# A change to a kernel

A Trainium2 kernel in raw Bass. Each change is traced through the code before it is run; then its result is given, and at the end why.

## The inputs

From the reference program:

~~~python
kernel_name = 'mk_decoder_preln_d1_seqx_r4_13fee8'
~~~

The reference program's inputs, by name, type and shape:

~~~text
x: float32 [16, 128, 256]
ctx_1024: float32 [16, 128, 256]
L0_attn_Wqkv: float32 [256, 1536]
L0_attn_Wout: float32 [512, 256]
L0_xattn_w_q: float32 [1024, 256]
L0_xattn_w_k: float32 [1024, 256]
L0_xattn_w_v: float32 [1024, 256]
L0_xattn_w_o: float32 [256, 1024]
L0_ffn_W_fc: float32 [1024, 256]
L0_ffn_ln_w: float32 [1024]
L0_ffn_ln_b: float32 [1024]
L0_ffn_W_proj: float32 [256, 1024]
~~~

## The kernel

This version passes the check below. Parts that the changes do not touch are left out, as marked.

~~~python
from contextlib import ExitStack
import concourse.bass as bass
from concourse import mybir
F32 = mybir.dt.float32
F32R = mybir.dt.float32r
BF16 = mybir.dt.bfloat16
ALU = mybir.AluOpType
ACT = mybir.ActivationFunctionType
AX_X = mybir.AxisListType.X
P = 128
B, T, D = 16, 128, 256
NB = 2
G = B // NB
# ... lines 14 to 45 left out
class Phase:
    def __init__(self, sem, norm, tag, units, tiles=0):
# ... lines 48 to 54 left out
        self.xn_ready = sem(tag + "_xn_ready")
        self.lnt_done = sem(tag + "_lnt_done")
        self.ln_half = sem(tag + "_ln_half")
# ... lines 58 to 61 left out
        self.resid_done = sem(tag + "_resid_done")
class AttentionPhase(Phase):
    def __init__(self, sem, norm, tag, units, tiles):
# ... lines 65 to 75 left out
        self.v_ready = sem(tag + "_v_ready")
        self.W = tiles // 2
    def products(self, w):
        raise NotImplementedError
    def blocks_of(self, b):
        return max(w for w in range(self.W) if any(p[0] == b for p in self.products(w))) + 1
    def pair_heads(self, buf, w):
        raise NotImplementedError
class SelfPhase(AttentionPhase):
# ... lines 85 to 88 left out
    def products(self, w):
        return [(b, TH * q + 2 * w + h, h, 2 * b + q, 2 * b + q) for b in range(NB) for q in range(2) for h in range(2)]
    def pair_heads(self, buf, w):
        return buf[:, :, w:4:2, :]
# ... lines 93 to 96 left out
class CrossPhase(AttentionPhase):
# ... lines 98 to 104 left out
    def products(self, w):
        return [(w // 2, 2 * (4 * (w % 2) + s) + h, h, s, s) for s in range(TH) for h in range(2)]
    def pair_heads(self, buf, w):
        return buf[:, w // 2, 4 * (w % 2):4 * (w % 2) + 4, :]
# ... lines 109 to 126 left out
def decoder_program(nc, x_d, ctxT_d, wqkv_d, wout_d, wx_d, wfcT_d, wprojT_d, lnw_d, lnb_d, const_d, out_d):
    with ExitStack() as ctx:
# ... lines 129 to 196 left out
        vB = sb("vB", [P, NB, I2], at=r_v)
# ... lines 198 to 235 left out
        bh_ready, bl_ready, cb_summed, cb_ready = (sem(n) for n in ("bh_ready", "bl_ready", "cb_summed", "cb_ready"))
# ... lines 237 to 239 left out
        A = SelfPhase(sem, norm_x, "a", 6, T1)
        X = CrossPhase(sem, norm_x, "b", 12, T2)
        C = FfnPhase(sem, norm_f, "c", 4)
        Z = FfnPhase(sem, norm_f, "z", 4)
        def bcast(ap, n):
            return ap.unsqueeze(2).to_broadcast([P, ap.shape[1], n])
        def f32(ap):
            return ap.bitcast(F32)
        def qk_bank(n, c):
            p, s = ps_p, ps_s
            early = {0: (s[0], s[1], ps_t[0], p[0]), 1: (p[1], ps_o, p[0], p[1]), 2: (p[1], p[0], s[0], p[1])}
            return early.get(n, (p[1], p[1], p[0], p[1]))[c] if isinstance(n, int) else (p[1], p[1], p[0], p[1])[c]
        def v_bank(n, b):
            early = {0: (ps_t[1], ps_o), 1: (ps_s[0], ps_s[1])}
            return early.get(n, ps_p)[b] if isinstance(n, int) else ps_p[b]
        late = [ps_x, ps_t[0]]
        z_bank = [ps_t[1], ps_x]
        def g_of(m, b):
            return gz[b] if isinstance(m, int) and m == G - 1 else g[b]
        def wait_if(engine, semaphore, value):
            if not isinstance(value, int) or value > 0:
                engine.wait_ge(semaphore, value)
        block = ctx.enter_context(nc.Block())
        @block.sync
        def _(sp):
            x_v = x_d.rearrange("(b t) d -> t b d", t=T)
            w1_v = wqkv_d.rearrange("(c p) n -> p c n", p=P)
            def w1_load(k):
                sp.dma_start(w1raw[:, :, W1_COLS[k]], w1_v[:, :, W1_COLS[k]]).then_inc(ld_w1[k], 16)
            sp.dma_start(x_sb[:, 0:NB, :], x_v[:, 0:NB, :]).then_inc(ld_x0, 16)
            w1_load(0)
            sp.dma_start(const[:, :, :], const_d[:, 0:3 * P].rearrange("p (k n) -> p k n", k=3)).then_inc(ld_c, 16)
            w1_load(1)
            w1_load(2)
            sp.dma_start(x_sb[:, NB:2 * NB, :], x_v[:, NB:2 * NB, :]).then_inc(ld_x1, 16)
            w1_load(3)
            sp.dma_start(mask_raw[:, :, :], const_d[:, 3 * P:].rearrange("p (k n) -> p k n", k=2)).then_inc(ld_m, 16)
            sp.dma_start(woraw[:, :, :], wout_d.rearrange("(c p) n -> p c n", p=P)).then_inc(ld_wo, 16)
            sp.dma_start(x_sb[:, 2 * NB:B, :], x_v[:, 2 * NB:B, :]).then_inc(ld_xr, 16)
            ctx_v = ctxT_d.rearrange("(c p) n -> p c n", p=P)
            def ctx_load(n):
                wait_if(sp, X.cl_ready, n)
                sp.dma_start(craw[:, :, :], ctx_v[:, :, bass.ds(n * GT, GT)]).then_inc(ld_ctx, 16)
            def w2_load(i):
                wait_if(sp, w2_ready, i)
                sp.dma_start(stage[:, :], wx_d[bass.ds(i, 1), :, :].rearrange("a p n -> p (a n)")).then_inc(ld_w2, 16)
            w2_load(0)
            ctx_load(0)
            sp.dma_start(lnw_bc[:, :], lnw_d.partition_broadcast(P)).then_inc(ld_ln, 16)
            sp.dma_start(lnb_col[:, :], lnb_d).then_inc(ld_ln, 16)
            with sp.Fori(1, WP) as i:
                w2_load(i)
            ctx_load(1)
            sp.wait_ge(A.out_ready, NB * G)
            sp.dma_start(fraw[:, 0, :].rearrange("p (c n) -> p c n", c=DC),
                         wfcT_d.rearrange("(c p) n -> p c n", p=P)).then_inc(ld_f, 16)
            sp.dma_start(fraw[:, 1, :].rearrange("p (c n) -> p c n", c=FC),
                         wprojT_d.rearrange("(c p) n -> p c n", p=P)).then_inc(ld_f, 16)
            with sp.Fori(2, G) as n:
                ctx_load(n)
            out_v = out_d.rearrange("(b t) d -> t b d", t=T)
            with sp.Fori(0, G - 1) as i:
                sp.wait_ge(C.resid_done, i + 1)
                sp.dma_start(out_v[:, bass.ds(NB * i, NB), :], x_sb[:, bass.ds(NB * i, NB), :]).then_inc(st_out, 16)
            for b in range(NB):
                row = NB * (G - 1) + b
                sp.wait_ge(Z.resid_done, NB + b + 1)
                sp.dma_start(out_v[:, row:row + 1, :], x_sb[:, row:row + 1, :]).then_inc(st_out, 16)
            sp.wait_ge(st_out, 16 * (G - 1 + NB))
        @block.tensor
        def _(pe):
            mm = nc.tensor.matmul
            xh, xl, fh, fl = norm_x.xh, norm_x.xl, norm_f.xh, norm_f.xl
            def product(out, lh, ll, rh, rl, first, last):
                mm(out, lh, rh, start=first, stop=False)
                mm(out, lh, rl, start=False, stop=False)
                return mm(out, ll, rh, start=False, stop=last)
            def ln_transposes(ph, n):
                pe.wait_ge(ph.xn_ready, n + 1)
                for b in range(NB):
                    for c in range(DC):
                        last = nc.tensor.transpose(ps_x[:, c * GT + b * T:c * GT + (b + 1) * T],
                                                   ph.norm.xn[:, b, c * P:(c + 1) * P], ident)
                last.then_inc(ph.lnt_done, 1)
            def av_waits(ph, i, w):
                pe.wait_ge(ph.pt_ready, 2 * (i * ph.W + w + 1))
                wait_if(pe, ph.ol_ready, i * ph.W + w)
# ... lines 327 to 337 stand in the diff
                last.then_inc(ph.av_done, 1)
            def tr_with_ln(ph, i, w, ln, n, count):
                def block(r, c):
                    rows, j, h = slice(HD * r, HD * r + HD), c // TH, c % TH
                    return nc.tensor.transpose(ps_t[r][:, c * HD:(c + 1) * HD],
                                               prob[rows, (2 * w + j) % 4, h * P:(h + 1) * P], ident[rows, rows])
                def ln_block(r, k):
                    rows, b, c = slice(HD * r, HD * r + HD), k // DC, k % DC
                    at = c * GT + b * T + HD * r
                    return nc.tensor.transpose(ps_x[:, at:at + HD], ln.norm.xn[rows, b, c * P:(c + 1) * P],
                                               ident[rows, rows])
                for k in range(12):
                    if k < 4:
                        low = ln_block(0, k)
                        if k == 3:
                            low.then_inc(ln.ln_half, 1)
                    else:
                        low = block(0, k - 4)
                        if k == 11:
                            low.then_inc(ph.transposed, 1)
                    if k == 8:
                        pe.wait_ge(ln.ln_half, count)
                    high = block(1, k) if k < 8 else ln_block(1, k - 8)
                high.then_inc(ln.lnt_done, 1)
            def tr(ph, i, w):
                for j in range(2):
                    for h in range(TH):
                        c = j * TH + h
                        for r in range(2):
                            rows = slice(HD * r, HD * r + HD)
                            last = nc.tensor.transpose(ps_t[r][:, c * HD:(c + 1) * HD],
                                                       prob[rows, (2 * w + j) % 4, h * P:(h + 1) * P],
                                                       ident[rows, rows])
                last.then_inc(ph.transposed, 1)
            def project_out(ph, i, b, wh, wl, nj, bank):
                pe.wait_ge(ph.ol_ready, i * ph.W + ph.blocks_of(b))
                for j in range(nj):
                    last = product(bank[:, b * D:(b + 1) * D], oh[:, b, j, :], ol[:, b, j, :], wh(j), wl(j),
                                   j == 0, j == nj - 1)
                last.then_inc(ph.out_ready, 1)
            def a_qk(n, c, slot):
                xh, xl = norm_x.halves[slot]
                pe.wait_ge(A.xl_ready, n + 1)
                for ab in range(2):
                    col = (2 * c + ab) * P
                    for d in range(DC):
                        last = product(qk_bank(n, c)[:, ab * GT:(ab + 1) * GT], w1h[:, d, col:col + P],
                                       w1l[:, d, col:col + P], xh[:, d, :], xl[:, d, :], d == 0, d == DC - 1)
                last.then_inc(A.pj_ready, 1)
            def a_qk_first():
                xh, xl = norm_x.halves[0]
                bank = qk_bank(0, 0)
                pe.wait_ge(A.xh_ready, 1)
                for ab in range(2):
                    for d in range(DC):
                        out, cols = bank[:, ab * GT:(ab + 1) * GT], slice(ab * P, ab * P + P)
                        mm(out, w1h[:, d, cols], xh[:, d, :], start=ab == 0 and d == 0, stop=False)
                        mm(out, w1l[:, d, cols], xh[:, d, :], start=False, stop=False)
                pe.wait_ge(A.xl_ready, 1)
                for ab in range(2):
                    for d in range(DC):
                        out, cols = bank[:, ab * GT:(ab + 1) * GT], slice(ab * P, ab * P + P)
                        last = mm(out, w1h[:, d, cols], xl[:, d, :], start=False, stop=ab == 1 and d == DC - 1)
                last.then_inc(A.pj_ready, 1)
            def a_v(n, b, slot):
                xh, xl = norm_x.halves[slot]
                for d in range(DC):
                    last = product(v_bank(n, b)[:, :], xh[:, d, b * T:(b + 1) * T], xl[:, d, b * T:(b + 1) * T],
                                   w1h[:, d, 2 * I1:], w1l[:, d, 2 * I1:], d == 0, d == DC - 1)
                last.then_inc(A.pj_ready, 1)
            def a_s(i):
                pe.wait_ge(A.rotated, 4 * i + 4)
                wait_if(pe, A.masked, i * T1)
                pe.wait_ge(A.v_ready, NB * i + (1 if i > 1 else 2))
                for b in range(NB):
                    for q in range(2):
                        cols = slice((2 * b + q) * P, (2 * b + q + 1) * P)
                        for ab in range(2):
                            for h in range(TH):
                                r = slice(32 * h, 32 * h + 32)
                                last = mm(ps_a[h][:, cols], ropec[r, 2 * q + 1, ab, b * T:(b + 1) * T],
                                          ropec[r, 2 * q, ab, b * T:(b + 1) * T], start=ab == 0, stop=ab == 1)
                last.then_inc(A.s_ready, 1)
            def a_out(i, bank):
                for b in range(NB):
                    project_out(A, i, b, lambda j: woh[:, j, :], lambda j: wol[:, j, :], I1 // P, bank)
            def wx(k, piece, lo, hi):
                return w2[:, k, piece, lo:hi]
            def b_pairs(n, c, base, src_h, src_l, freed, per_group, count, between):
                wait_if(pe, freed, n * per_group + count)
                if between is not None:
                    pe.wait_ge(between[0], between[1] + c % 2)
                for s in range(2):
                    col = (2 * c + s) * P
                    for d in range(DC):
                        last = product(ps_p[c % 2][:, s * GT:(s + 1) * GT], wx(0, base + d, col, col + P),
                                       wx(1, base + d, col, col + P), src_h[:, d, :], src_l[:, d, :],
                                       d == 0, d == DC - 1)
                last.then_inc(X.pj_ready, 1)
            def b_q(n, c, between=None):
                pe.wait_ge(X.xl_ready, n + 1)
                freed = [(X.v_ready, 4, -1), (X.v_ready, 4, 0), (X.ka_ready, 1, 1), (X.kd_ready, 3, 1)][c]
                b_pairs(n, c, 0, xh, xl, *freed, between)
            def b_k(n, c):
                pe.wait_ge(X.cl_ready, n + 1)
                b_pairs(n, c, 2, ch, cl, X.q_ready, 4, c + 1, None)
            def b_v(n, b, s, between=None):
                freed, per_group, count = (X.v_ready, 4, s + 1) if b else (X.kd_ready, 3, s + 2)
                pe.wait_ge(freed, n * per_group + count)
# ... lines 447 to 472 left out
            def c_fc(m, b, freed, count, banks=ps_p):
# ... lines 474 to 477 left out
                for s in range(2):
                    pe.wait_ge(freed, count + s)
# ... lines 480 to 484 left out
            def c_tr_half(m, b, s, freed, count, banks=ps_p):
# ... lines 486 to 489 left out
                pe.wait_ge(freed, count)
# ... lines 491 to 494 left out
            def c_tr(m, b, *freed, banks=ps_p):
                for s in range(2):
                    c_tr_half(m, b, s, *freed[s], banks=banks)
            def c_tr_waits(m, b, freed, count):
                pe.wait_ge(C.gn_ready, NB * m + b + 1)
                pe.wait_ge(freed, count)
# ... lines 501 to 520 left out
            ln_transposes(A, 0)
# ... lines 522 to 529 left out
            ln_transposes(A, 1)
# ... lines 531 to 535 left out
            pe.wait_ge(A.v_ready, 2)
# ... lines 537 to 546 left out
            ln_transposes(A, 2)
            tr_waits(A, 0, 0)
# ... lines 549 to 553 left out
            av(A, 0, 0, vA[:, 0, :, :])
            tr_waits(A, 0, 1)
# ... lines 556 to 564 left out
            tr_waits(A, 1, 0)
            av(A, 0, 1, vA[:, 0, :, :])
# ... lines 567 to 570 left out
            ln_transposes(A, 3)
            pe.wait_ge(A.roped, 8 + 4)
            a_v(2, 1, 0)
            def a_step(i, par, m):
                n = i + 1
                av_waits(A, i - 1, 0)
                av(A, i - 1, 0, vA[:, 1 - par, :, :])
                pe.wait_ge(A.xl_ready, n + 1)
                a_s(i)
                tr_waits(A, i - 1, 1)
                tr(A, i - 1, 1)
                pe.wait_ge(A.v_ready, NB * i + 2)
                a_qk(n, 0, 1 - par)
                pe.wait_ge(A.masked, T1 * i + 1)
                a_out(i - 2, ps_p[0])
                pe.wait_ge(A.roped, 4 * n + 1)
                a_qk(n, 1, 1 - par)
                pe.wait_ge(A.resid_done, i - 1)
                a_qk(n, 2, 1 - par)
                av_waits(A, i - 1, 1)
                tr_waits(A, i, 0)
                av(A, i - 1, 1, vA[:, 1 - par, :, :])
                tr(A, i, 0)
                pe.wait_ge(A.roped, 4 * n + 2)
                a_qk(n, 3, 1 - par)
                pe.wait_ge(A.roped, 4 * n + 3)
                a_v(n, 0, 1 - par)
                pe.wait_ge(A.masked, T1 * i + T1)
                if m is None:
                    ln_transposes(X, 0)
                else:
                    ln_transposes(A, m)
                pe.wait_ge(A.roped, 4 * n + 4)
                a_v(n, 1, 1 - par)
            pe.wait_ge(wo_ready, 1)
            for i in range(2, G - 2):
                a_step(i, i % 2, i + 2)
            a_step(G - 2, 0, None)
            i = G - 1
            av_waits(A, i - 1, 0)
            av(A, i - 1, 0, vA[:, 0, :, :])
            pe.wait_ge(X.xl_ready, 1)
            a_s(i)
            tr_waits(A, i - 1, 1)
            tr(A, i - 1, 1)
            pe.wait_ge(A.v_ready, NB * G)
            a_out(i - 2, ps_p[1])
            pe.wait_ge(w2_ready, 4)
            pe.wait_ge(A.masked, T1 * i + 1)
            b_q(0, 0)
            pe.wait_ge(A.resid_done, i - 1)
            b_q(0, 1)
            b_k(0, 0)
            b_k(0, 1)
            av_waits(A, i - 1, 1)
            tr_waits(A, i, 0)
            av(A, i - 1, 1, vA[:, 0, :, :])
            tr(A, i, 0)
            b_q(0, 2)
            b_q(0, 3)
            pe.wait_ge(A.masked, T1 * G)
            a_out(i - 1, ps_x)
            av_waits(A, i, 0)
            tr_waits(A, i, 1)
            av(A, i, 0, vA[:, 1, :, :])
            tr(A, i, 1)
            b_s(0, 0)
            b_k(0, 2)
            b_k(0, 3)
            av_waits(A, i, 1)
            av(A, i, 1, vA[:, 1, :, :])
            b_s(0, 1)
            pe.wait_ge(w2_ready, 6)
            b_v(0, 0, 0)
            b_v(0, 0, 1)
            pe.wait_ge(A.resid_done, G - 1)
            a_out(i, ps_x)
            def gamma_total():
                pe.wait_ge(abs_summed, 4)
                pe.wait_ge(ones_ready, 1)
                pe.wait_ge(X.masked, T2 + 6)
                mm(ps_s[0][:, 0:4], ones_t[:, :], asum[:, :], start=True, stop=True).then_inc(gam_summed, 1)
            def bias_row():
                pe.wait_ge(bl_ready, 1)
                pe.wait_ge(tern_ready, 4)
                pe.wait_ge(X.resid_done, NB + 1)
                for j in range(FC):
                    mm(ps_x[:, 0:D], bh[:, j, :], wpj[:, j, :], start=j == 0, stop=False)
                    last = mm(ps_x[:, 0:D], bl[:, j, :], wpj[:, j, :], start=False, stop=j == FC - 1)
                last.then_inc(cb_summed, 1)
# ... lines 661 to 683 stand in the diff
                late_ln = start or isinstance(m, int) and m == 1
                if late_ln:
                    b_group(i, 0)
                else:
                    b_group(i, 0, ln=X, n=n, ln_freed=(X.resid_done, NB * i - 1))
                b_s(i, 2)
# ... lines 690 to 705 stand in the diff
                if not start:
                    pe.wait_ge(X.xl_ready, n + 1)
                    b_out(i - 1, 1)
                for c in range(2):
                    b_q(n, c, (C.hl_ready, 4 * mo + 1) if mo is not None else None)
                for c in range(2):
                    b_k(n, c)
                if m is not None:
                    b_group(i, 2, ln=C, n=m, ln_freed=(X.resid_done, NB * i))
                else:
                    b_group(i, 2)
                b_s(n, 0)
                for c in range(2, 4):
                    b_q(n, c)
                for c in range(2, 4):
                    b_k(n, c)
                if mo is None:
                    b_group(i, 3)
                else:
                    b_group(i, 3, mo, X.kd_ready, 3 * n + 3)
                b_s(n, 1)
                if mo is not None:
                    pe.wait_ge(C.xl_ready, m + 1)
                    c_out(mo, 0, ps_x)
                if m is not None:
                    if isinstance(m, int) and m == 0:
                        pe.wait_ge(tern_ready, 2)
                    if mo is not None:
                        c_fc(m, 0, C.hl_ready, 4 * mo + 3)
                    else:
                        c_fc(m, 0, X.kd_ready, 3 * n + 2)
                if mo is not None:
                    c_out(mo, 1, ps_x)
                if mo is not None:
                    c_fc(m, 1, C.g_ready, 4 * m + 1)
                    pe.wait_ge(C.resid_done, mo + 1)
                elif m is not None:
                    pe.wait_ge(C.xl_ready, m + 1)
                else:
                    pe.wait_ge(X.xl_ready, n + 1)
                    pe.wait_ge(w2_ready, WP)
                b_out(i, 0)
                if mo is None and m is not None:
                    c_fc(m, 1, C.g_ready, 4 * m + 1)
                for s in range(2):
                    b_v(n, 0, s, (C.g_ready, 4 * m + 3) if m is not None else None)
            b_step(0, 1, None, None)
            b_step(1, 2, 0, None)
            bias_row()
            b_step(2, 3, 1, 0)
            for i in range(3, G - 1):
                b_step(i, i + 1, i - 1, i - 2)
            i, z, m, mo = G - 1, G - 1, G - 2, G - 3
            def z_ln(b):
                pe.wait_ge(Z.xn_ready, b + 1)
                if b:
                    pe.wait_ge(Z.xl_ready, b)
                for c in range(DC):
                    last = nc.tensor.transpose(ps_t[0][:, c * GT + b * T:c * GT + (b + 1) * T],
                                               norm_f.xn[:, b, c * P:(c + 1) * P], ident)
                last.then_inc(Z.lnt_done, 1)
            b_group(i, 0)
            b_s(i, 2)
            b_v(i, 1, 0)
            pe.wait_ge(X.resid_done, NB * i - 1)
            b_out(i - 1, 1)
            b_v(i, 1, 1)
# ... lines 773 to 779 stand in the diff
            b_out(i, 0)
            av_waits(X, i, 3)
            av(X, i, 3, vB)
            c_fc(m, 1, C.hl_ready, 4 * mo + 3)
            z_ln(0)
            pe.wait_ge(Z.resid_done, 1)
            b_out(i, 1)
            c_fc(z, 0, C.g_ready, 4 * m + 1, ps_s)
            c_tr(m, 0, (C.g_ready, 4 * m + 3), (C.g_ready, 4 * m + 4))
            z_ln(1)
            c_out(mo, 0, ps_t[1])
            c_fc(z, 1, C.g_ready, 4 * z + 1, ps_s)
            c_tr(m, 1, (Z.resid_done, 2), (Z.xl_ready, 2), banks=late)
            c_out(mo, 1, ps_t[1])
            c_out(m, 0, ps_o)
            c_tr(z, 0, (C.hl_ready, 4 * m + 1), (C.hl_ready, 4 * m + 2))
            c_out(m, 1, ps_o)
            c_tr(z, 1, (C.g_ready, 4 * z + 3), (C.g_ready, 4 * z + 4), banks=ps_s)
            pe.wait_ge(C.resid_done, mo + 1)
            c_out(z, 0, z_bank[0])
            c_out(z, 1, z_bank[1])
        @block.scalar
        def _(act):
            def copy(out, in_):
                return nc.scalar.activation(out, in_, ACT.Copy)
            def a_hi(n, slot):
                act.wait_ge(A.lnt_done, n + 1)
                if not (isinstance(n, int) and n < 2):
                    act.wait_ge(A.pj_ready, (n - 1) * A.U)
                copy(norm_x.halves[slot][0][:, :, :], ps_x[:, :].rearrange("p (c n) -> p c n", c=DC)).then_inc(A.xh_ready, 1)
            def x_hi(ph, n):
                act.wait_ge(ph.lnt_done, n + 1)
                wait_if(act, ph.pj_ready, n * ph.U)
                copy(ph.norm.xh[:, :, :], ps_x[:, :].rearrange("p (c n) -> p c n", c=DC)).then_inc(ph.xh_ready, 1)
            def exp(ph, i, t):
                act.wait_ge(ph.masked, i * ph.T + t + 1)
                for h in range(TH):
                    p = prob[:, t % 4, h * P:(h + 1) * P]
                    last = nc.scalar.activation(p, p, ACT.Exp, bias=mx[:, t % 4, h:h + 1], scale=-1.0,
                                                accum_out=sm[:, t % 4, h:h + 1])
                last.then_inc(ph.exped, 1)
            def pt_copy(ph, i, w):
                act.wait_ge(ph.transposed, i * ph.W + w + 1)
                wait_if(act, ph.av_done, i * ph.W + w)
                for r in range(2):
                    both = probT[:, :, :].rearrange("p j (h q) -> p (j h) q", h=TH)
                    copy(both[:, :, HD * r:HD * r + HD], ps_t[r][:, :].rearrange("p (c q) -> p c q", q=HD)
                         ).then_inc(ph.pt_ready, 1)
            def o_hi(ph, i, w):
                act.wait_ge(ph.av_done, i * ph.W + w + 1)
                wait_if(act, ph.out_ready, NB * i - (1 if ph is X and w < 2 else 0))
                copy(ph.pair_heads(oh, w), ph.pair_bank(ps_o)).then_inc(ph.oh_ready, 1)
            def a_v(n, b, par):
                act.wait_ge(A.pj_ready, n * A.U + 4 + b + 1)
                if not (isinstance(n, int) and n < 2):
                    act.wait_ge(A.av_done, (n - 1) * A.W)
                copy(vA[:, par, b, :], v_bank(n, b)[:, :]).then_inc(A.v_ready, 1)
            def table_for(func):
                nc.scalar.activation(warm[:, :], neghalf[:, 0:1], func)
            def w2_split_hi(p):
                act.wait_ge(ld_w2, 16 * (p + 1))
                copy(w2[:, 0, bass.ds(p, 1), :].rearrange("p a n -> p (a n)"), stage[:, :]).then_inc(w2_hi, 1)
            def w1_split_hi(k):
                act.wait_ge(ld_w1[k], 16)
                cols = W1_COLS[k]
                copy(w1h[:, :, cols], w1raw[:, :, cols]).then_inc(w1h_ready, 1)
            def masks_out(k, m):
                copy(m[:, :, :], mask_raw[:, k, :].unsqueeze(1).to_broadcast([P, TH, P])).then_inc(masks_ready, 1)
            w1_split_hi(0)
            act.wait_ge(ld_c, 16)
            nc.scalar.activation(cs_q[:, :, :], const[:, 0:2, :], ACT.Copy, scale=SCALE).then_inc(masks_ready, 1)
            w1_split_hi(1)
            a_hi(0, 0)
            w1_split_hi(2)
            w1_split_hi(3)
            act.wait_ge(ld_m, 16)
            masks_out(0, mask_w)
            masks_out(1, mask_c)
            act.wait_ge(ld_wo, 16)
            copy(woh[:, :, :], woraw[:, :, :]).then_inc(woh_done, 1)
# ... lines 860 to 877 left out
            def a_step(i, par, m):
# ... lines 879 to 895 left out
                if m is None:
                    ctx_hi(0)
                    act.wait_ge(A.pj_ready, A.U * (G - 1))
                    x_hi(X, 0)
# ... lines 900 to 909 left out
            def b_v(n, b, s):
# ... lines 911 to 915 left out
                copy(vB[:, b, s * 512:(s + 1) * 512], ps_p[s][:, :]).then_inc(X.v_ready, 1)
# ... lines 917 to 953 left out
                wait_if(act, abs_summed, k)
                nc.scalar.activation(stage[:, :], fraw[:, k // 2, k % 2 * F:(k % 2 + 1) * F], ACT.Abs,
                                     accum_out=asum[:, k:k + 1]).then_inc(abs_summed, 1)
            def c_gelu(m, b, banks=ps_p):
                for s in range(2):
                    act.wait_ge(C.pj_ready, m * C.U + 2 * b + s + 1)
                    if not (isinstance(m, int) and m in (0, G - 1)):
                        act.wait_ge(C.gt_ready, 2 * (NB * (m - 1) + b + 1))
                    nc.scalar.activation(g_of(m, b)[:, s * 512:(s + 1) * 512], banks[s][:, :], ACT.Gelu
                                         ).then_inc(C.g_ready, 1)
            def c_hi(m, b, banks=ps_p):
                if not (isinstance(m, int) and m == 0):
                    act.wait_ge(C.out_ready, NB * (m - 1) + b + 1)
                for s in range(2):
                    act.wait_ge(C.gt_ready, 2 * (NB * m + b) + s + 1)
                    copy(hTh[:, b, 4 * s:4 * s + 4, :], banks[s][:, :].rearrange("p (j n) -> p j n", j=4)
                         ).then_inc(C.hh_ready, 1)
            def c_hi_64(m, b):
                if not (isinstance(m, int) and m == 0):
                    act.wait_ge(C.out_ready, NB * (m - 1) + b + 1)
                act.wait_ge(C.gt_ready, 2 * (NB * m + b) + 2)
                for r in range(2):
                    copy(hTh[:, b, :, r * HD:(r + 1) * HD], ps_p[r][:, :].rearrange("p (j n) -> p j n", j=FC)
                         ).then_inc(C.hh_ready, 1)
            def z_hi(b):
                act.wait_ge(Z.lnt_done, b + 1)
                act.wait_ge(C.pj_ready, (G - 2) * C.U + 2 * (b + 1))
                copy(norm_f.xh[:, :, b * T:(b + 1) * T],
                     ps_t[0][:, :].rearrange("p (c n) -> p c n", c=DC)[:, :, b * T:(b + 1) * T]
                     ).then_inc(Z.xh_ready, 1)
            def b_first():
                pt_copy(X, 0, 0)
                b_v(0, 1, 0)
                exp(X, 0, 4)
                b_v(0, 1, 1)
                x_hi(X, 1)
                exp(X, 0, 5)
                ctx_hi(1)
                o_hi(X, 0, 0)
                pt_copy(X, 0, 1)
                b_q(1, 0)
                b_q(1, 1)
                exp(X, 0, 6)
                exp(X, 0, 7)
                b_k(1, 0)
                o_hi(X, 0, 1)
                pt_copy(X, 0, 2)
                b_q(1, 2)
                exp(X, 1, 0)
                b_q(1, 3)
                exp(X, 1, 1)
                act.wait_ge(w2_ready, WP)
                abs_sum(0)
                o_hi(X, 0, 2)
                pt_copy(X, 0, 3)
                abs_sum(1)
                exp(X, 1, 2)
                b_v(1, 0, 0)
                exp(X, 1, 3)
                b_v(1, 0, 1)
                abs_sum(2)
                abs_sum(3)
            def b_step(i, n, m, mo):
                o_hi(X, i - 1, 3)
                pt_copy(X, i, 0)
                exp(X, i, 4)
                b_v(i, 1, 0)
                b_v(i, 1, 1)
                if n is not None:
                    x_hi(X, n)
                    ctx_hi(n)
                if mo is not None:
                    c_hi_64(mo, 0)
                exp(X, i, 5)
                o_hi(X, i, 0)
                pt_copy(X, i, 1)
                exp(X, i, 6)
                if n is not None:
                    b_q(n, 0)
                    b_q(n, 1)
# ... lines 1034 to 1042 stand in the diff
                    b_q(n, 3)
                    exp(X, n, 1)
                if mo is not None:
                    c_hi_64(mo, 1)
                o_hi(X, i, 2)
                pt_copy(X, i, 3)
                if n is not None:
                    exp(X, n, 2)
                table_for(ACT.Gelu)
                c_gelu(m, 0)
                c_gelu(m, 1)
                table_for(ACT.Exp)
                if n is not None:
                    exp(X, n, 3)
                    b_v(n, 0, 0)
                    b_v(n, 0, 1)
            b_first()
            b_step(1, 2, 0, None)
            act.wait_ge(cb_summed, 1)
            copy(cb[:, :], ps_x[:, 0:D]).then_inc(cb_ready, 1)
            b_step(2, 3, 1, 0)
            with act.Fori(3, G - 1) as i:
                b_step(i, i + 1, i - 1, i - 2)
            i, z, m, mo = G - 1, G - 1, G - 2, G - 3
            o_hi(X, i - 1, 3)
            pt_copy(X, i, 0)
            b_v(i, 1, 0)
            exp(X, i, 4)
            b_v(i, 1, 1)
            exp(X, i, 5)
            o_hi(X, i, 0)
            pt_copy(X, i, 1)
            c_hi(mo, 0)
            x_hi(C, m)
            exp(X, i, 6)
            exp(X, i, 7)
            o_hi(X, i, 1)
            pt_copy(X, i, 2)
            table_for(ACT.Gelu)
            c_gelu(m, 0, ps_s)
            o_hi(X, i, 2)
            pt_copy(X, i, 3)
            c_hi(mo, 1)
            o_hi(X, i, 3)
            c_gelu(m, 1)
            z_hi(0)
            c_gelu(z, 0, ps_s)
            z_hi(1)
            c_hi(m, 0)
            c_gelu(z, 1, ps_s)
            c_hi(m, 1, late)
            c_hi(z, 0)
            c_hi(z, 1, ps_s)
        @block.vector
        def _(dve):
            tt = nc.vector.tensor_tensor
            def x_row(b):
                return x_sb[:, b, :] if isinstance(b, int) else x_sb[:, bass.ds(b, 1), :].rearrange("p a d -> p (a d)")
            def x_stats(ph, n):
                for b in range(NB):
                    last = nc.vector.bn_stats(ph.norm.stats[:, b, :], x_row(n * NB + b))
                last.then_inc(ph.stats_done, 1)
                dve.wait_ge(ph.stats_done, n + 1)
                nc.vector.memset(scratch[:, :], 0.0)
                for b in range(NB):
                    last = nc.vector.bn_aggr(ph.norm.mv[:, b, :], ph.norm.stats[:, b, :])
                last.then_inc(ph.aggr_done, 1)
                dve.wait_ge(ph.aggr_done, n + 1)
                nc.vector.tensor_scalar(ph.norm.vareps[:, :], ph.norm.mv[:, :, 1], LN_EPS, None, ALU.add
                                        ).then_inc(ph.vareps_done, 1)
            def x_norm(ph, n):
                dve.wait_ge(ph.rstd_ready, n + 1)
                wait_if(dve, ph.lnt_done, n)
                for b in range(NB):
                    last = nc.vector.tensor_scalar(ph.norm.xn[:, b, :], x_row(n * NB + b), ph.norm.mv[:, b, 0:1],
                                                   ph.norm.rstd[:, b:b + 1], ALU.subtract, ALU.mult)
                last.then_inc(ph.xn_ready, 1)
            def a_lo(n, slot):
                dve.wait_ge(A.xh_ready, n + 1)
                xh, xl = norm_x.halves[slot]
# ... lines 1123 to 1145 left out
            def resid(ph, i, bank):
                dve.wait_ge(ph.out_ready, NB * i + NB)
                xs = x_sb[:, bass.ds(NB * i, NB), :]
                tt(xs, bank[:, :].rearrange("p (b d) -> p b d", b=NB), xs, ALU.add).then_inc(ph.resid_done, 1)
# ... lines 1150 to 1325 left out
            def b_resid(i, b):
                dve.wait_ge(X.out_ready, NB * i + b + 1)
                row = x_row(NB * i + b)
                tt(row, ps_x[:, b * D:(b + 1) * D], row, ALU.add).then_inc(X.resid_done, 1)
# ... lines 1330 to 1332 left out
            def b_step(i, n, n2, m, mo):
# ... lines 1334 to 1352 left out
                if not start:
                    b_resid(i - 1, 1)
                    dve.wait_ge(X.resid_done, NB * (m + 1))
# ... lines 1356 to 1411 left out
            def z_resid(b):
                dve.wait_ge(X.out_ready, NB * z + b + 1)
                row = x_row(NB * z + b)
                tt(row, ps_x[:, b * D:(b + 1) * D], row, ALU.add).then_inc(Z.resid_done, 1)
            def z_stats(b):
                dve.wait_ge(Z.resid_done, b + 1)
# ... lines 1418 to 1423 left out
            def z_norm(b):
                dve.wait_ge(Z.rstd_ready, b + 1)
                dve.wait_ge(C.lnt_done, z)
                nc.vector.tensor_scalar(norm_f.xn[:, b, :], x_row(NB * z + b), norm_f.mv[:, b, 0:1],
                                        norm_f.rstd[:, b:b + 1], ALU.subtract, ALU.mult).then_inc(Z.xn_ready, 1)
# ... lines 1429 to 1436 left out
            def z_out(b):
# ... lines 1438 to 1440 left out
                tt(row, z_bank[b][:, b * D:(b + 1) * D], row, ALU.add).then_inc(Z.resid_done, 1)
# ... lines 1442 to 1447 left out
            dve.wait_ge(X.resid_done, NB * (m + 1))
# ... lines 1449 to 1491 left out
        def _(pool):
# ... lines 1493 to 1541 left out
            def a_step(i, m):
# ... lines 1543 to 1545 left out
                elif not (isinstance(i, int) and i == 1):
# ... lines 1547 to 1576 left out
            def add_bias_row(m):
                pool.wait_ge(C.xn_ready, m + 1)
                xs = x_sb[:, bass.ds(NB * m, NB), :]
                tt(xs, xs, cb[:, :].unsqueeze(1).to_broadcast([P, NB, D]), ALU.add).then_inc(C.cb_added, 1)
            def b_step(i, n, n2, m, mo):
# ... lines 1582 to 1589 left out
                if m is not None:
                    x_rstd(C, m)
                    pool.wait_ge(C.xn_ready, m + 1)
# ... lines 1593 to 1610 left out
            pool.wait_ge(cb_ready, 1)
# ... lines 1612 to 1619 left out
            def z_bias(b):
                pool.wait_ge(Z.xn_ready, b + 1)
# ... lines 1622 to 1625 left out
            pool.wait_ge(C.xn_ready, m + 1)
# ... lines 1627 to 1681 left out
~~~

## The check

Each version is built for the chip and then run in the instruction-level simulator with its race detector on. The run must end, and the outputs must be finite and agree with the reference within bounds. A version can fail by a data race, a semaphore race, a deadlock, NaN or inf, wrong values, a read of memory that it has not written, or a refusal by the build. The simulator fills memory that was never written with NaN and refuses most reads of bytes that still belong to an earlier tile.

## Change 1, to the kernel above

~~~diff
--- before.py
+++ after.py
@@ -327,11 +327,8 @@
             def tr_waits(ph, i, w):
                 pe.wait_ge(ph.normed, i * ph.T + 2 * w + 2)
                 wait_if(pe, ph.pt_ready, 2 * (i * ph.W + w))
-            def av(ph, i, w, v, next_waits=None):
-                products = ph.products(w)
-                for k, (b, head, buf, h, col) in enumerate(products):
-                    if next_waits is not None and k == len(products) - 2:
-                        next_waits()
+            def av(ph, i, w, v):
+                for b, head, buf, h, col in ph.products(w):
                     half = slice(HD * (head % 2), HD * (head % 2) + HD)
                     last = mm(ps_o[half, col * P:(col + 1) * P], v[:, b, head * HD:(head + 1) * HD],
                               probT[:, buf, h * P:(h + 1) * P], start=True, stop=True)
@@ -661,23 +658,18 @@
             def b_group(i, w, mo=None, freed=None, count=None, ln=None, n=None, ln_freed=None):
                 pi, pw = (i, w - 1) if w else (i - 1, 3)
                 first = isinstance(i, int) and i == 0 and w == 0
-                def transposes_wait():
-                    tr_waits(X, i, w)
-                    if mo is not None:
-                        c_tr_waits(mo, w // 2, freed, count)
-                    if ln is not None:
-                        pe.wait_ge(*ln_freed)
-                        pe.wait_ge(ln.xn_ready, n + 1)
-                if first:
-                    transposes_wait()
-                else:
+                if not first:
                     av_waits(X, pi, pw)
-                    av(X, pi, pw, vB, transposes_wait)
+                    av(X, pi, pw, vB)
+                tr_waits(X, i, w)
                 if ln is not None:
+                    pe.wait_ge(*ln_freed)
+                    pe.wait_ge(ln.xn_ready, n + 1)
                     tr_with_ln(X, i, w, ln, n, n if ln is X else n + 1)
                 else:
                     tr(X, i, w)
                 if mo is not None:
+                    c_tr_waits(mo, w // 2, freed, count)
                     c_tr_64(mo, w // 2)
             def b_step(i, n, m, mo):
                 start = m is None
@@ -690,16 +682,18 @@
                 b_v(i, 1, 0)
                 b_v(i, 1, 1)
                 if start:
-                    b_group(i, 1, ln=X, n=n, ln_freed=(A.resid_done, G))
+                    pe.wait_ge(A.resid_done, G)
+                    ln_transposes(X, n)
                 elif late_ln:
                     pe.wait_ge(X.resid_done, NB * i - 1)
-                    b_group(i, 1, mo, X.v_ready, 4 * i + 4, X, n, (cb_ready, 1))
+                    pe.wait_ge(cb_ready, 1)
+                    ln_transposes(X, n)
+                elif mo is None:
+                    gamma_total()
+                if mo is None:
+                    b_group(i, 1)
                 else:
-                    if mo is None:
-                        gamma_total()
-                        b_group(i, 1)
-                    else:
-                        b_group(i, 1, mo, X.v_ready, 4 * i + 4)
+                    b_group(i, 1, mo, X.v_ready, 4 * i + 4)
                 if isinstance(m, int) and m == 0:
                     pe.wait_ge(thr_step, 1)
                 b_s(i, 3)
@@ -773,7 +767,9 @@
             b_group(i, 1)
             b_s(i, 3)
             c_tr(mo, 0, (X.v_ready, 4 * i + 3), (X.v_ready, 4 * i + 4))
-            b_group(i, 2, ln=C, n=m, ln_freed=(X.resid_done, NB * i))
+            pe.wait_ge(X.resid_done, NB * i)
+            ln_transposes(C, m)
+            b_group(i, 2)
             c_fc(m, 0, X.masked, T2 * G - 1, ps_s)
             c_tr(mo, 1, (C.hl_ready, 4 * mo + 1), (C.hl_ready, 4 * mo + 2))
             b_group(i, 3)
@@ -1034,9 +1030,9 @@
                 exp(X, i, 7)
                 if n is not None:
                     b_k(n, 0)
-                x_hi(C, m)
                 o_hi(X, i, 1)
                 pt_copy(X, i, 2)
+                x_hi(C, m)
                 if n is not None:
                     b_q(n, 2)
                     exp(X, n, 0)
~~~

### Trace

1. The diff, hunk by hunk.
 - `av`: the `next_waits` hook is removed. The same matmuls go to `ps_o` from `v` and `probT`.
 - `b_group`: the waits of `transposes_wait` now stand after `av`. The `c_tr_waits` call moves to just before `c_tr_64`. The call `tr_with_ln(X, i, w, ln, n, n if ln is X else n + 1)` is a context line and keeps its count.
 - `b_step` on PE: for `start` and for the other `late_ln` case, `b_group(i, 1, ..., X, n, ...)` becomes `ln_transposes(X, n)` followed by a `b_group(i, 1, ...)` without `ln`. This touches `ps_x`, `X.xn_ready`, `X.lnt_done` and `X.ln_half`. `gamma_total()` moves into an `elif`.
 - PE tail: `b_group(i, 2, ln=C, ...)` becomes `ln_transposes(C, m)` plus `b_group(i, 2)`. This touches `ps_x`, `C.lnt_done` and `C.ln_half`.
 - ACT `b_step`: `x_hi(C, m)` moves from before `o_hi(X, i, 1)` to after `pt_copy(X, i, 2)`.

2. The `av` and `b_group` waits. Before, `tr_waits` ran ahead of the last two matmuls of `av`; now it runs after all of them. Could the wait need something that only comes later? `tr_waits(X, i, w)` needs `normed` from the vector or pool side and `pt_ready >= 2*(4i+w)`, which is produced by `pt_copy` of the preceding block. `av_waits(X, pi, pw)` already asks for `pt_ready >= 2*(4*pi+pw+1)`, the same number: for i=0, w=1 both are 2. The `pt_ready` part of the wait is met by the time `av` starts. Moving `tr_waits` later loses no ordering for the transposes, since it still precedes `tr`.

3. `c_tr_waits` now stands after `tr(X, i, w)`, directly ahead of `c_tr_64`. The transposes of `tr` write `ps_t[r]`, while in ACT `c_hi_64` the results of `c_tr_64` are read from `ps_p[r]`. The C wait guards only the C transposes by that reading; the body of `c_tr_64` is left out. The first use is in `b_step(2, 3, 1, 0)`, where `mo` is 0.

4. PE `b_step(0, 1, None, None)`. `start` is true, so `late_ln` is true and `b_group(0, 0)` runs with `first` true: no `av`, then `tr_waits` and `tr`. Then come `b_s(0, 2)`, `b_v(0, 1, 0)` and `b_v(0, 1, 1)`. Now `pe.wait_ge(A.resid_done, G)` (G = 8) and `ln_transposes(X, 1)` run. The latter waits for `X.xn_ready >= 2`, writes `ps_x` and ends with `last.then_inc(ph.lnt_done, 1)`, giving `X.lnt_done` = 2.
 Is `ps_x` free? Its last user was `a_out(i, ps_x)` for i = 7, and `resid` for that group raises `A.resid_done` to 8 after its read. The wait closes it.

5. ACT in `b_first`: does it keep pace with that order? The order is `pt_copy(X, 0, 0)`, `b_v(0,1,0)`, `exp 4`, `b_v(0,1,1)`, `x_hi(X, 1)`. `x_hi` waits for `X.lnt_done >= 2`, which now arrives earlier, and `X.pj_ready >= 12`. The 4 q, 4 k and 4 v products of group 0 give exactly 12, all issued by then. After that `o_hi(X, 0, 0)` waits for `av_done >= 1`, which comes from `b_group(0, 1)`. No cycle appears here.

6. The removed call carried another increment. Old `b_group(0, 1, ln=X, n=1, ...)` ran `tr_with_ln`, which holds `low.then_inc(ln.ln_half, 1)` at k = 3 and `pe.wait_ge(ln.ln_half, count)` at k = 8, with count = n = 1. So the old sequence for X was: n=1 raises to 1 and waits for 1; n=2 raises to 2 and waits for 2; n=3 raises to 3 and waits for 3. The counts agree with one increment per group starting at n = 1. Group 0 of X went through `ln_transposes(X, 0)`, which has no `ln_half` increment, so n rather than n + 1 is the right count.
 Does `ln_transposes` raise `ln_half`? Its only increment is `last.then_inc(ph.lnt_done, 1)`. After the change `X.ln_half` is still 0 at the end of `b_step(0, ...)`.

7. PE `b_step(1, 2, 0, None)`. `m` = 0, so `start` is false and `isinstance(m, int) and m == 1` is false; `late_ln` is false. The unchanged branch runs `b_group(i, 0, ln=X, n=n, ln_freed=(X.resid_done, NB * i - 1))` with n = 2. Its `av(X, 0, 3, vB)`, `tr_waits`, `X.resid_done >= 1` and `X.xn_ready >= 3` come first.
 Can those be met? `X.resid_done >= 1` is the residual after `b_out(0, 0)`, issued late in `b_step(0)`. They are the same conditions as before.
 Then `tr_with_ln(X, 1, 0, X, 2, 2)` starts. k = 0..3 issue `ln_block(0, k)` and `block(1, k)`; the k = 3 low block raises `X.ln_half` from 0 to 1. k = 4..7 issue the attention blocks. At k = 8 PE executes `pe.wait_ge(ln.ln_half, 2)`.

8. Who can bring `X.ln_half` to 2? The printed increments of `ln_half` are only the one in `tr_with_ln`, on PE itself. The next call of it for X lies behind this wait in the same PE stream. The increment at k = 3 happens once per call. So PE stops at value 1 against 2.
 Could a left-out line raise it? The old n = 1 wait used count 1 to order the low `ps_x` writes before the high ones in different row tiles. An extra earlier increment would have made that wait empty. The printed counts match exactly without one, and no printed engine code touches `ln_half` elsewhere.

9. The rest of the program behind the stop: `high.then_inc(ln.lnt_done, 1)` never fires, so ACT's `x_hi(X, 2)` in `b_step(1, 2, 0, None)` waits for `X.lnt_done >= 3` forever. The DVE and pool work of later groups, and `C.resid_done`, which the store loop of `sp` waits for, follow.

10. The remaining places, briefly. `b_step(2, 3, 1, 0)` would drop a second X increment, so n = 4 would wait for 4 with only two increments made. For C, m = 0 uses count 1 and gets its own increment, and the tail replaces the last one with nothing waiting after it, so C's counts stay right. `x_hi(C, m)` after `pt_copy(X, i, 2)`: that copy needs `transposed`, raised in `b_group(i, 2)` by the k = 11 low block, and PE reaches it without needing `C.xh_ready` first. That closes without a cycle, but it is reached only after step 7's stop.

11. Weighing. The new accesses before the stop, chiefly the early `ln_transposes(X, 1)` into `ps_x`, are covered by `A.resid_done >= G`. The missing `X.ln_half` increment is certain on every schedule: in `b_step(1, ...)` PE waits for 2 while the semaphore can only be 1. The forecast is a hang on the tensor queue in group 1 of the cross-attention phase.

Verdict before the run: it deadlocks (chance of passing: 3 in 100).

### Result

The version deadlocked.

~~~text
DeadlockException: Deadlock detected!
simulate(): machine quiescent with 47 timeline(s) still parked — deadlock:
  core 0 I-2276: parked on SemWait { wait: SyncWait { sync_type: semaphore, id: 164, ant_name: Some("b_ln_half"), wait_mode: sem_ge_imm, wait_value: Some(2), wait_reg: None }, receive_overhead_ns: 29 }
  core 0 I-5956: parked on SemWait { wait: SyncWait { sync_type: semaphore, id: 175, ant_name: Some("b_transposed"), wait_mode: sem_ge_imm, wait_value: Some(5), wait_reg: None }, receive_overhead_ns: 4 }
  core 0 I-7306: parked on SemWait { wait: SyncWait { sync_type: semaphore, id: 170, ant_name: Some("b_s_ready"), wait_mode: sem_ge_imm, wait_value
~~~

## Trying a fix

Steps 6 to 8 found it: semaphore 164, `b_ln_half`, with `wait_value: Some(2)`, is the wait for n = 2. Step 10's later X waits need the same mend: calls n = 2, 4, 5, 6, 7 must count 1, 2, 3, 4, 5.

~~~diff
--- before.py
+++ after.py
@@ -666,5 +666,5 @@
                     pe.wait_ge(*ln_freed)
                     pe.wait_ge(ln.xn_ready, n + 1)
-                    tr_with_ln(X, i, w, ln, n, n if ln is X else n + 1)
+                    tr_with_ln(X, i, w, ln, n, max(n - 2, 1) if ln is X else n + 1)
                 else:
                     tr(X, i, w)
~~~

`max(n - 2, 1)` gives 1 for n = 2 and 2 to 5 for n = 4 to 7, one per increment made, so each wait still covers its own low `ps_x` blocks. The PE loop is a Python `range`, so n is an integer. C keeps n + 1. The main risk is a hidden second fault from the moved `x_hi(C, m)` or the later waits; the printed orders show no cycle and no uncovered write there. Chance of passing: 88 in 100.

The patched version passed the check.

The pass bears out the count: the patch cures the fault, with every merged X call waiting for its own low blocks. It gives up no part of the change, but ties the count to which groups use `ln_transposes`. "must count 1, 2, 3, 4, 5" holds only while `ln_transposes` leaves `ln_half` alone. C needs no mend. The try's "no cycle and no uncovered write there" went by the printed lines alone; the body of `c_tr_64` and much of the vector and pool code are left out, and for those only the pass speaks. The later counts were not run alone, and the patched version was not run on a chip.

## Why change 1 failed

The rule, from the code, is that a threshold must not exceed the increments that can be made before it is met, and must still require the increment whose work it orders. Before the change, the n = 1 call supplied the increment that the count n relied on. A chip would hang too (not run): the Trainium skill's page on debugging hangs lists unsatisfiable semaphore waits as a cause.

The trace in hindsight. The forecast was right, by the true cause. Steps 6 to 8 decided it.

Step 9 is false in "ACT's `x_hi(X, 2)` in `b_step(1, 2, 0, None)` waits for `X.lnt_done >= 3` forever". ACT runs `pt_copy(X, i, 0)` earlier in that step, and it needs `X.transposed >= 5`, whose increment at k = 11 also lies behind PE's wait. ACT never reaches `x_hi(X, 2)`.

Step 3 rested on the left-out body of `c_tr_64`. The result settles step 8's doubt about an unseen increment.

The second shortfall in step 10 is mended in the patched version, where n = 4 waits for 2 and gets 2.

To carry over. When a change swaps one helper for another that does the same work, list every semaphore the old one raised and recount each later absolute threshold on it, as with `ln_half` here, including those in calls the diff leaves untouched.
